# A change to a kernel

A Trainium2 kernel in Tile. Each change is traced through the code before it is run; then its result is given, and at the end why.

## The inputs

From the reference program:

~~~python
kernel_name = 'mk_sandwich_d1_jaxref_r4_36db59'
~~~

The reference program's inputs, by name, type and shape:

~~~text
L0_attn_x: float32 [8, 512, 512]
L0_attn_W_dkv: float32 [512, 128]
L0_attn_b_dkv: float32 [128]
L0_attn_W_dq: float32 [512, 128]
L0_attn_b_dq: float32 [128]
L0_attn_W_uk: float32 [128, 0]
L0_attn_b_uk: float32 [0]
L0_attn_W_uv: float32 [128, 512]
L0_attn_b_uv: float32 [512]
L0_attn_W_uq: float32 [128, 0]
L0_attn_b_uq: float32 [0]
L0_attn_W_qr: float32 [128, 512]
L0_attn_b_qr: float32 [512]
L0_attn_W_kr: float32 [512, 512]
L0_attn_b_kr: float32 [512]
L0_attn_W_o: float32 [512, 512]
L0_attn_b_o: float32 [512]
L0_ffn_SU_ug: float32 [512]
L0_ffn_SU_dp: float32 [2048]
L0_ffn_Wscale_ug: float32 [4096]
L0_ffn_Wscale_dp: float32 [512]
L0_ffn_W_up: float32 [2048, 512]
L0_ffn_W_gate: float32 [2048, 512]
L0_ffn_W_down: float32 [512, 2048]
~~~

## The kernel

This version passes the check below. Parts that the changes do not touch are left out, as marked.

~~~python
import math
from contextlib import ExitStack
import concourse.bass as bass
import concourse.tile as tile
from concourse import mybir
from concourse.bass import ds, ts
from concourse.masks import make_identity
from concourse._compat import with_exitstack
F32 = mybir.dt.float32
BF16 = mybir.dt.bfloat16
I32 = mybir.dt.int32
AF = mybir.ActivationFunctionType
ALU = mybir.AluOpType
AX = mybir.AxisListType
P = 128
NB, S, D = 8, 512, 512
DH, GH = 32, 4
NK = D // P
NT = S // P
INTER = 2048
NI = INTER // P
EPS = 1e-5
QSCALE = 1.0 / math.sqrt(DH)
C_BDKV, C_BDQ, C_BKR, C_BQR = 0, 1, 2, 6
# ... lines 25 to 45 left out
):
    nc = tc.nc
    PSUM = bass.MemoryType.PSUM
    const = ctx.enter_context(tc.tile_pool(name="const", bufs=1))
    stat = ctx.enter_context(tc.tile_pool(name="stat", bufs=12))
    dram = ctx.enter_context(tc.tile_pool(name="x1", bufs=1, space=bass.MemoryType.DRAM))
    x1d = [dram.tile([S, D], F32, name=f"x1d{b}", tag=f"x1d{b}") for b in range(NB)]
# ... lines 53 to 59 left out
    wsdp_bc = const.tile([P, D], F32, name="wsdp_bc")
    su = const.tile([P, NK, 1], F32, name="su")
    wsu = const.tile([P, NI], F32, name="wsu")
    bqs = const.tile([P, NK], F32, name="bqs")
    def scales():
        nc.vector.tensor_scalar_mul(bqs, pv[:, C_BQR : C_BQR + NK], QSCALE)
        nc.vector.tensor_scalar_mul(su[:, :, 0], pv[:, C_SU : C_SU + NK], 1.0 / math.sqrt(D))
# ... lines 67 to 70 left out
    qkv = ctx.enter_context(tc.tile_pool(name="a_qkv", bufs=2))
    xpool = ctx.enter_context(tc.tile_pool(name="a_x", bufs=1))
    xt_p = ctx.enter_context(tc.tile_pool(name="a_xt", bufs=2))
    def bn(dst, src, name):
        st = stat.tile([P, 6], F32, tag="st", name=f"st_{name}")
        nc.vector.bn_stats(out=st, in_=src)
        nc.vector.bn_aggr(out=dst, in_=st)
# ... lines 78 to 91 left out
    NP = NB // 2
# ... lines 93 to 97 left out
    wdd = dram.tile([P, NI * D], F32, name="wdd", tag="wdd")
    def room_of(u, name):
        pool, tag = (xpool, "x") if u % 3 == 0 else (xt_p, "xT")
        return pool.tile([P, NT, D], F32, tag=tag, name=name).rearrange("p t d -> p (t d)")
    def load_unit(p, i, what):
        t = room_of(units.index((p, i, what)), f"w_{p}_{i}_{what}")
        w = t.rearrange("p (s k m) -> p s k m", k=2, m=P)
        wt[p, i, what] = w
        for h in range(2):
            nc.sync.dma_start(
                out=w[:, 2 * h : 2 * h + 2].rearrange("p s k m -> p (s k) m"),
                in_=wsrc[what][:, ts(i + h * NH, P)].rearrange("(k p) m -> p k m", p=P),
# ... lines 110 to 116 left out
    rows = [(b, t) for b in range(NB) for t in range(NT)]
    room = {}
    xrow, xflat, xb = {}, {}, {}
    def in_load(j):
        b, t = rows[j]
        xrow[j] = room["xin"](f"xin_{b}_{t}")
        nc.sync.dma_start(out=xrow[j], in_=x1d[b][ts(t, P), :])
# ... lines 124 to 127 left out
    def in_shift(j):
        xr_, mv, rs = xrow[j]
        xrow[j] = xr_, rs, shift_of(mv, rs, 1, f"f{j}")
    def in_norm(j):
        xr_, rs, sh = xrow[j]
        nc.scalar.activation(xr_, xr_, AF.Identity, bias=sh[:, 0:1], scale=rs[:, 0:1])
        xrow[j] = xr_
    def in_step(j, had, n):
        if had:
            in_had(j)
            if j + 2 < n:
                in_shift(j + 2)
            return
        in_flip(j)
        if j + 3 < n:
            in_load(j + 3)
        if j + 1 < n:
            in_norm(j + 1)
        if j + 2 < n:
            in_stats(j + 2)
    def in_flip(j):
        ps = room["bank"](f"fxt_{j}").rearrange("p (k q) -> p k q", k=NK)
        for k in range(NK):
            nc.tensor.transpose(ps[:, k, :], xrow[j][:, ts(k, P)], ident)
        xflat[j] = room["flat"](f"xflat_{j}")
        nc.vector.tensor_mul(xflat[j], ps, su.to_broadcast([P, NK, P]))
    def in_had(j):
        b, t = rows[j]
        if t == 0:
            if b < 4:
                xb[b] = qkv.tile([P, NK, S], F32, tag=("kT", "qT")[b % 2], name=f"xb_{b}")
            else:
                xb[b] = home[b - 4] if b < 6 else xb[b - 6]
        ps = room["bank"](f"fxh_{j}").rearrange("p (k q) -> p k q", k=NK)
        nc.tensor.matmul(ps, lhsT=h128, rhs=xflat[j], start=True, stop=True)
# ... lines 163 to 169 left out
        d = xb[b][:, :, ts(t, P)]
# ... lines 171 to 173 left out
    def operand(p, k):
# ... lines 175 to 179 left out
        if p == 0 and k < 2:
            home.append(qkv.tile([P, NT, D], F32, tag="v", name=f"T{k + 1}"))
        if p == 0:
            o[f"T{k + 1}"] = home[k % 2][:, 2 * (k // 2) : 2 * (k // 2) + 2]
        else:
            b, half = [(0, 0), (0, 1), (1, 1), (1, 0)][k]
            o[f"T{k + 1}"] = xb[2 * p - 2 + b][:, 2 * half : 2 * half + 2]
        a, b = [(b12, b11), (b22, o.get("T1")), (b22, b12), (b21, o.get("T2"))][k]
        nc.vector.tensor_sub(o[f"T{k + 1}"], a, b)
    with ExitStack() as actx:
        wa = actx.enter_context(tc.tile_pool(name="wa", bufs=1))
        row = actx.enter_context(tc.tile_pool(name="a_row", bufs=4))
        cproj = actx.enter_context(tc.tile_pool(name="a_c", bufs=1))
        rp = actx.enter_context(tc.tile_pool(name="a_rope", bufs=3))
        pp = actx.enter_context(tc.tile_pool(name="a_p", bufs=1))
        fo = actx.enter_context(tc.tile_pool(name="a_fold", bufs=1))
        op = actx.enter_context(tc.tile_pool(name="a_o", bufs=2))
        sm = actx.enter_context(tc.tile_pool(name="a_sm", bufs=2))
        ps_s = actx.enter_context(tc.tile_pool(name="ps_s", bufs=3, space=PSUM))
        ps_o = actx.enter_context(tc.tile_pool(name="ps_o", bufs=1, space=PSUM))
        ps_f = actx.enter_context(tc.tile_pool(name="ps_f", bufs=1, space=PSUM))
        rdram = actx.enter_context(
            tc.tile_pool(name="rd", bufs=2, space=bass.MemoryType.DRAM)
        )
        actx.enter_context(tc.manual_schedule())
        xs, xr = {}, {}
        def load_x(b, by=1):
            xs[b] = xpool.tile([P, NT, D], F32, tag="x", name=f"x{b}")
            xv = x[b].rearrange("(c p) d -> p c d", p=P)
            for c in range(0, NT, by):
                nc.sync.dma_start(out=xs[b][:, c : c + by, :], in_=xv[:, c : c + by, :])
        def load_row(b, t):
            if b < NB - 1:
# ... lines 213 to 219 stand in the diff
        busy = ps_f.tile([P, S], F32, tag="f", name="busy")
        def keep_busy(n):
            for _ in range(n):
                nc.tensor.matmul(
                    busy[:, 0:P], lhsT=wsdp_bc[:, 0:P], rhs=wsdp_bc[:, P : 2 * P], start=True, stop=True
                )
        load_x(0)
        keep_busy(11)
        wdkv_sb = wa.tile([P, NK, P], F32, name="wdkv_sb")
        wdq_sb = wa.tile([P, NK, P], F32, name="wdq_sb")
        wkr_sb = wa.tile([P, NK, D], F32, name="wkr_sb")
        wuv_sb = wa.tile([P, D], F32, name="wuv_sb")
        wqr_sb = wa.tile([P, D], F32, name="wqr_sb")
        wo_sb = wa.tile([P, NK, D], F32, name="wo_sb")
        cs = wa.tile([P, 2, S], F32, name="cs")
        nc.sync.dma_start(out=wkr_sb, in_=wkr.rearrange("(k p) m -> p k m", p=P))
        nc.sync.dma_start(out=wdq_sb, in_=wdq.rearrange("(k p) m -> p k m", p=P))
        nc.sync.dma_start(out=wqr_sb, in_=wqr)
        nc.sync.dma_start(out=cs, in_=rope)
        ident_b = wa.tile([P, P], BF16, name="ident_b")
        ones_b = wa.tile([P, P], BF16, name="ones_b")
        ones_f = wa.tile([P, DH], F32, name="ones_f")
        bo3 = wa.tile([P, D], BF16, name="bo3")
        parts = []
        for i in range(2):
            parts.append(wa.tile([P, NT, GH, DH], BF16, name=f"parts{i}"))
        swap = [(i + DH // 2) % DH for i in range(DH)]
        xn, xT, cT, qT, kT, vv = {}, {}, {}, {}, {}, {}
        end = []
        def bank(wide, name):
            if wide or end:
                return ps_s.tile([P, 2, S], F32, tag="s", name=name)[:, 0, :]
            return ps_f.tile([P, S], F32, tag="f", name=name)
        made, small = [], []
        def out_bias_in():
            lin = row.tile([P, S], F32, tag="y", name="bo_in")
            nc.sync.dma_start(out=lin, in_=b_o.partition_broadcast(P))
# ... lines 257 to 262 left out
            made.append((lin, rep, repv))
        def out_bias():
            lin, rep, repv = made.pop()
            ps = bank(False, "ps_bo")
            for k in range(NK):
                nc.tensor.matmul(
                    ps, lhsT=repv[:, k, :], rhs=wo_sb[:, k, :], start=(k == 0), stop=(k == NK - 1)
                )
            nc.scalar.copy(rep, ps)
            small.append(lambda: nc.vector.tensor_add(lin, rep, lin))
            hi = row.tile([P, S], F32, tag="y", name="bo_hi")
            def upper_row():
                nc.vector.tensor_single_scalar(
                    hi.bitcast(I32), lin.bitcast(I32), -65536, op=ALU.bitwise_and
                )
            def keep(src, r):
                if r == 0:
                    nc.vector.tensor_scalar_mul(bo3, src, ident[:, 0:1])
                else:
                    nc.vector.scalar_tensor_tensor(
                        bo3, src, ident[:, r : r + 1], bo3, ALU.mult, ALU.add
                    )
            for r in range(2):
                small.append(upper_row)
                small.append(lambda r=r: keep(hi, r))
                small.append(lambda: nc.vector.tensor_sub(lin, lin, hi))
            small.append(lambda: keep(lin, 2))
        stats = {}
        def x_stats(b, t):
            if t == 0:
                stats[b] = stat.tile([P, NT, 2], F32, tag="mvx", name=f"mvx_{b}")
            bn(stats[b][:, t, :], xs[b][:, t, :], f"x{b}_{t}")
            if t == NT - 1:
                stats[b] = stats[b], inverse_std(stats[b], NT, f"x{b}")
# ... lines 297 to 299 left out
        def x_norm(b, t):
            rs, sh = stats[b]
            xn[b, t] = row.tile([P, D], F32, tag="xn", name=f"xn_{b}_{t}", bufs=3)
            nc.scalar.activation(
                xn[b, t], xs[b][:, t, :], AF.Identity, bias=sh[:, t : t + 1], scale=rs[:, t : t + 1]
            )
        def x_flip(b, t, wide=False):
            if t == 0:
                xT[b] = xt_p.tile([P, NK, S], F32, tag="xT", name=f"xT_{b}")
            ps = bank(wide, f"xt_{b}_{t}").rearrange("p (k q) -> p k q", k=NK)
            for k in range(NK):
                nc.tensor.transpose(ps[:, k, :], xn[b, t][:, ts(k, P)], ident)
            def leave():
                nc.scalar.copy(xT[b][:, :, ts(t, P)], ps)
            if wide:
                return leave
            leave()
        def compress(b, what, wide=False):
            w, col = {"ckv": (wdkv_sb, C_BDKV), "cq": (wdq_sb, C_BDQ)}[what]
            ps = bank(wide, f"ps_{what}_{b}")
            for k in range(NK):
                nc.tensor.matmul(
                    ps, lhsT=w[:, k, :], rhs=xT[b][:, k, :], start=(k == 0), stop=(k == NK - 1)
                )
            c = cproj.tile([P, S], F32, tag=what, name=f"{what}_{b}")
            nc.scalar.activation(c, ps, AF.Identity, bias=pv[:, col : col + 1])
            cT[b, what] = c
        def rotate(dst, ps, bias, scale, name, first=None, second=None):
            lin = rp.tile([P, S], F32, tag="lin", name=f"lin_{name}")
            nc.scalar.activation(lin, ps, AF.Identity, bias=bias, scale=scale)
            rotation(dst, lin, name, first, second)
        def rotation(dst, lin, name, first=None, second=None):
            def rest():
                rot = rp.tile([P, S], F32, tag="rot", name=f"rot_{name}", bufs=2)
                nc.vector.stream_shuffle(rot, lin, swap)
                (first or nc.gpsimd).tensor_mul(lin, lin, cs[:, 0, :])
                (second or nc.gpsimd).tensor_mul(rot, rot, cs[:, 1, :])
# ... lines 337 to 345 stand in the diff
            ps = bank(wide, f"ps_k_{b}_{g}")
            for k in range(NK):
                nc.tensor.matmul(
                    ps,
                    lhsT=wkr_sb[:, k, ts(g, P)],
                    rhs=xT[b][:, k, :],
                    start=(k == 0),
                    stop=(k == NK - 1),
                )
            rotate(
                kT[b][:, g, :], ps, pv[:, C_BKR + g : C_BKR + g + 1], 1.0, f"k{b}_{g}",
            )
        def query(b, g, wide=False):
            if g == 0:
                qT[b] = qkv.tile([P, NK, S], F32, tag="qT", name=f"qT_{b}")
            ps = bank(wide, f"ps_q_{b}_{g}")
            nc.tensor.matmul(
                ps, lhsT=wqr_sb[:, ts(g, P)], rhs=cT[b, "cq"], start=True, stop=True
            )
            rotate(
                qT[b][:, g, :], ps, bqs[:, g : g + 1], QSCALE, f"q{b}_{g}",
                *([nc.vector] * 2 if wide and b == g == 0 else []),
            )
        def value(b, t, wide=False):
            if t == 0:
                vv[b] = qkv.tile([P, NT, D], F32, tag="v", name=f"v_{b}")
            ps = bank(wide, f"ps_v_{b}_{t}")
            nc.tensor.matmul(
                ps, lhsT=cT[b, "ckv"][:, ts(t, P)], rhs=wuv_sb, start=True, stop=True
            )
            nc.scalar.copy(vv[b][:, t, :], ps)
        NF = D // 16
        folds = []
        def fold_load(n):
            w = fo.tile([P, NI, NF], F32, tag="w", name=f"fw_{n}", bufs=2)
            nc.sync.dma_start(
                out=w, in_=w_downT[:, ts(n, NF)].rearrange("(c p) m -> p c m", p=P)
            )
            folds.append((n, w))
        def fold(wide=False):
            n, w = folds.pop(0)
            ps = bank(wide, f"fd_{n}").rearrange("p (c m) -> p c m", c=NI)
            nc.tensor.matmul(ps, lhsT=h128, rhs=w, start=True, stop=True)
            z = fo.tile([P, NI, NF], F32, tag="z", name=f"fz_{n}")
            nc.scalar.copy(z, ps)
            fold_levels(n, w, z)
        def fold_levels(n, w, z):
            a = fo.tile([P, NI, NF], F32, tag="a", name=f"fa_{n}")
            def level(src, dst, h):
                sv = src.rearrange("p (a t b) n -> p a t (b n)", t=2, b=h)
                dv = dst.rearrange("p (a t b) n -> p a t (b n)", t=2, b=h)
                nc.vector.tensor_add(dv[:, :, 0, :], sv[:, :, 0, :], sv[:, :, 1, :])
                nc.vector.tensor_sub(dv[:, :, 1, :], sv[:, :, 0, :], sv[:, :, 1, :])
            def keep():
                nc.sync.dma_start(
                    out=wdd.rearrange("p (c m) -> p c m", c=NI)[:, :, ts(n, NF)], in_=w
                )
            levels.extend(
                [
                    lambda: level(z, a, 1),
                    lambda: level(a, z, 2),
                    lambda: level(z, a, 4),
                    lambda: level(a, w, 8),
                    keep,
                ]
            )
        levels = []
        HC = S // 2
        split_in_two = {}
        def half(h, ps, fn, b, what):
            cols = ts(h, HC)
            if fn is fold:
                n, w = folds[0]
                if h == 0:
                    split_in_two["z"] = fo.tile([P, NI, NF], F32, tag="z", name=f"fz_{n}")
                z = split_in_two["z"]
                blocks = ts(h, NI // 2)
                pv_ = ps.rearrange("p (c m) -> p c m", m=NF)
                nc.tensor.matmul(pv_, lhsT=h128, rhs=w[:, blocks, :], start=True, stop=True)
                def leave():
                    nc.scalar.copy(z[:, blocks, :], pv_)
                    if h == 1:
                        folds.pop(0)
                        fold_levels(n, w, z)
                return leave
            if fn is value:
                if what == h == 0:
                    vv[b] = qkv.tile([P, NT, D], F32, tag="v", name=f"v_{b}")
                nc.tensor.matmul(
# ... lines 435 to 440 stand in the diff
                w, bias = wkr_sb[:, :, ts(what, P)], pv[:, C_BKR + what : C_BKR + what + 1]
                if h == 0:
                    split_in_two["k"] = rp.tile([P, S], F32, tag="lin", name=f"lin_k{b}_{what}")
                dst = split_in_two["k"]
            else:
                w, col = {"ckv": (wdkv_sb, C_BDKV), "cq": (wdq_sb, C_BDQ)}[what]
                bias = pv[:, col : col + 1]
                if h == 0:
                    cT[b, what] = cproj.tile([P, S], F32, tag=what, name=f"{what}_{b}")
                dst = cT[b, what]
            for k in range(NK):
                nc.tensor.matmul(
                    ps, lhsT=w[:, k, :], rhs=xT[b][:, k, cols], start=k == 0, stop=k == NK - 1
                )
            def leave():
                nc.scalar.activation(dst[:, cols], ps, AF.Identity, bias=bias)
                if fn is key and h == 1:
                    rotation(kT[b][:, what, :], dst, f"k{b}_{what}")
            return leave
        brow, nms, pt, o_ps, o_sb, rec = {}, {}, {}, {}, {}, {}
        NG = NB * NK
        def row_max(n, qc):
            b, g = divmod(n, NK)
            if qc == 0:
                nms[n] = sm.tile([P, NT, GH], F32, tag="nm", name=f"nm_{n}")
            sp = [
                ps_s.tile([P, 2, S], F32, tag="s", name=f"s_{n}_{qc}_{h}") for h in range(2)
            ]
            for j in range(GH):
                rows = slice(j * DH, (j + 1) * DH)
                nc.tensor.matmul(
                    sp[j // 2][:, j % 2, :],
                    lhsT=qT[b][rows, g, ts(qc, P)],
# ... lines 474 to 495 left out
        def scores_t(n, c):
# ... lines 497 to 509 left out
            for j in range(GH):
                rows = slice(j * DH, (j + 1) * DH)
                nc.tensor.matmul(
                    sp[j // 2][:, j % 2, :],
                    lhsT=kT[b][rows, g, ts(c, P)],
                    rhs=qT[b][rows, g, :],
# ... lines 516 to 518 left out
            def weight(h):
                pt[n, c, h] = pp.tile(
                    [P, 2, S], F32, tag=f"p{c % 2}{h}", name=f"p_{n}_{c}_{h}", bufs=3 - c % 2
# ... lines 522 to 577 left out
        def divide(n):
            b, g = divmod(n, NK)
            if g == 0:
                oT[b] = op.tile([P, NK, S], F32, tag="oT", name=f"oT_{b}", bufs=1)
            nc.vector.tensor_mul(oT[b][:, g, :], o_sb[n], rec[n])
        def out_part(ps, b, qc, k):
            if k == 0:
                nc.tensor.matmul(ps, lhsT=ones_b, rhs=bo3, start=True, stop=False)
            nc.tensor.matmul(
                ps,
                lhsT=oT[b][:, k, ts(qc, P)],
# ... lines 589 to 592 left out
        def out_copy(ps, b, qc):
            ys[b, qc] = row.tile([P, D], F32, tag="y", name=f"y_{b}_{qc}")
            nc.scalar.copy(ys[b, qc], ps)
        def out_proj(b, qc):
            ps = bank(False, f"ps_y_{b}_{qc}")
# ... lines 598 to 600 left out
        def out_stats(b, qc):
# ... lines 602 to 604 left out
            if b < NB - 1:
# ... lines 606 to 609 left out
        def residual(b, qc):
            y, rs, sh = ys.pop((b, qc))
            nc.scalar.activation(y, y, AF.Identity, bias=sh[:, 0:1], scale=rs[:, 0:1])
            nc.gpsimd.tensor_add(y, xr[b, qc], y)
            ys[b, qc] = y
        def store(b, qc):
            nc.sync.dma_start(out=x1d[b][ts(qc, P), :], in_=ys.pop((b, qc)))
# ... lines 617 to 622 left out
        for t in range(NT):
            mv0.append(stat.tile([P, NT, 2], F32, tag="mvx", name=f"mvx_0_{t}"))
            bn(mv0[t][:, 0, :], xs[0][:, t, :], f"x0_{t}")
            norm0.append(inverse_std(mv0[t], 1, f"x0_{t}"))
# ... lines 627 to 630 left out
        for t in range(NT):
            xn[0, t] = row.tile([P, D], F32, tag="xn", name=f"xn_0_{t}", bufs=3)
            rs, sh = norm0[t]
            nc.scalar.activation(
                xn[0, t], xs[0][:, t, :], AF.Identity, bias=sh[:, 0:1], scale=rs[:, 0:1]
# ... lines 636 to 638 left out
            leaves.append(x_flip(0, t, True))
# ... lines 640 to 642 left out
        load_x(1, NT)
# ... lines 644 to 651 left out
        nc.vector.tensor_copy(ident_b, ident)
        for m in parts:
            nc.vector.memset(m, 0.0)
        key(0, 0, True)
        turn()
        compress(0, "cq", True)
        for t in range(NT - 1):
            x_stats(1, t)
        query(0, 0, True)
        turn()
        x_stats(1, NT - 1)
        key(0, 1, True)
        query(0, 1, True)
        turn()
        row_max(0, 0)
        row_max(0, 1)
        compress(0, "ckv", True)
        x_shift(1)
        row_max(0, 2)
        value(0, 0)
        value(0, 1, True)
        row_max(0, 3)
        for t in range(3):
            x_norm(1, t)
        key(0, 2)
        split(0)
        turn()
        row_max(1, 0)
        bias_rows(0)
        query(0, 2)
# ... lines 682 to 753 stand in the diff
        room["flat"] = lambda name: rp.tile([P, S], F32, tag="lin", name=name).rearrange(
            "p (k q) -> p k q", k=NK
        )
        room["a"] = room["flat"]
        room["z"] = lambda name: rp.tile([P, S], F32, tag="rot", name=name, bufs=2).rearrange(
            "p (k q) -> p k q", k=NK
        )
        room["bank"] = lambda name: bank(False, name)
# ... lines 762 to 771 stand in the diff
            if b > 0 and i - 2 in OUT:
                out_shift(b - 1, OUT[i - 2])
# ... lines 774 to 785 stand in the diff
            if b == NB - 1 and i == NK * NT - AHEAD + 1:
                end.append(True)
            second = scores_t(n, c)
# ... lines 789 to 802 stand in the diff
                bias_rows(n + 1)
                second()
            if c == 1 and n < NG - 1 or c == 3 and n < NG - 2:
                add_up(n, c)
            if n > NG - NK:
                if c == 1:
# ... lines 809 to 816 stand in the diff
            if u < NG * NT:
                row_max(*divmod(u, NT))
# ... lines 819 to 833 stand in the diff
            if b == NB - 2 and i == 8:
                for j in range(3):
                    in_load(j)
            elif b == NB - 2 and i == 11:
                in_stats(0)
                in_stats(1)
            elif b == NB - 2 and i == 13:
                in_shift(0)
                in_shift(1)
            elif b == NB - 2 and i == 14:
                in_norm(0)
            elif b == NB - 1 and 2 <= i < 5:
                load_unit(*units[i - 2])
            elif b == NB - 1 and 12 <= i:
# ... lines 848 to 856 stand in the diff
        weighed(NG - 1)
        b = NB - 1
        last = [
            ps_s.tile([P, 2, S], F32, tag="s", name=f"ps_y_{b}_{h}") for h in range(2)
        ]
        last = [last[qc // 2][:, qc % 2, :] for qc in range(NT)]
        while levels:
            levels.pop(0)()
        in_had(6)
        for k in range(NK):
            if k == 1:
                in_flip(7)
            elif k == 2:
                in_had(7)
                divide(NG - 2)
                sums(NG - 1, APART[NG - 1])
                divide(NG - 1)
            for qc in range(NT):
                out_part(last[qc], b, qc, k)
        for k in range(4):
            operand(0, k)
        for qc in range(NT):
            out_copy(last[qc], b, qc)
            out_stats(b, qc)
        for qc in range(NT):
            out_shift(b, qc)
        for qc in range(NT):
            y, rs, sh = ys.pop((b, qc))
            nc.vector.tensor_scalar(y, y, rs[:, 0:1], sh[:, 0:1], ALU.mult, ALU.add)
            nc.gpsimd.tensor_add(y, xr[b, qc], y)
            nc.gpsimd.dma_start(out=x1d[b][ts(qc, P), :], in_=y)
    fctx = ctx.enter_context(ExitStack())
    fctx.enter_context(tc.manual_schedule())
    fw = fctx.enter_context(tc.tile_pool(name="fw", bufs=1, reuse_waits="tile"))
    fs = fctx.enter_context(tc.tile_pool(name="fs", bufs=1, reuse_waits="tile"))
    ps_y = fctx.enter_context(tc.tile_pool(name="ps_y", bufs=1, space=PSUM, reuse_waits="tile"))
    ps_u = fctx.enter_context(tc.tile_pool(name="ps_u", bufs=4, space=PSUM, reuse_waits="tile"))
    def ubank(name):
        return ps_u.tile([P, S], F32, tag="u", name=name)
    room["xin"] = lambda name: fw.tile([P, D], F32, tag="xin", name=name, bufs=3)
# ... lines 897 to 903 left out
    def tt_tile(name):
        return fs.tile([P, 7 * P], F32, tag="tt", name=name, bufs=8)
    def pr_tile(name):
        return fs.tile([P, 2, S], F32, tag="pr", name=name, bufs=6)
# ... lines 908 to 959 left out
    psy0 = [ps_y.tile([P, D], F32, tag=f"y{t}", name=f"psy_0_{t}") for t in range(NT)]
# ... lines 961 to 963 left out
    wd_order = [f for b in range(NB - 1) for f in order_of(b)]
    wds = []
    def wd_load():
        if len(wds) < len(wd_order):
            t = fw.tile([P, D], F32, tag="wd", name=f"wd_{len(wds)}", bufs=3)
            nc.sync.dma_start(out=t, in_=wdd[:, ts(wd_order[len(wds)], D)])
            wds.append(t)
    wd_last = []
    def wd_load_last():
        n = len(wd_last)
        if n % 4 == 0:
            pool, tag = [(qkv, "kT"), (qkv, "qT"), (xt_p, "xT"), (xt_p, "xT")][n // 4]
            wd_home.append(
                xb[2 + n // 4] if n < 8 else pool.tile([P, NT, D], F32, tag=tag, name=f"wdl_{n // 4}")
            )
        wd_last.append(wd_home[-1][:, n % 4])
        nc.sync.dma_start(out=wd_last[n], in_=wdd[:, ts(order_of(NB - 1)[n], D)])
# ... lines 981 to 984 left out
    room["bank"] = ubank
    def product(p, i, what, n):
        w, rhs = wt[p, i, what], ops[p][OPERAND[n]]
        ps = ubank(f"{what}{n}_{p}_{i}")
# ... lines 989 to 994 left out
    def deep(p, i, n, gate, up, copied, place):
# ... lines 996 to 1000 left out
        def small(m):
# ... lines 1002 to 1004 left out
        if not inner:
            inner.extend(
                fs.tile([P, 2, HS], F32, tag="sig", name=f"inner{k}", bufs=4) for k in range(4)
            )
        turn = stream.index((p, i, n)) % 3
        m1, u2, m5, u3 = inner[0][:, 0], inner[0][:, 1], inner[1 + turn][:, 0], inner[1 + turn][:, 1]
        nc.scalar.copy(m1, small(1))
        nc.vector.tensor_add(gate[:, :HS], small(2), m1)
        place(1)
        nc.vector.tensor_add(u2, small(6), m1)
        nc.scalar.copy(m5, small(5))
        copied()
        place(2)
        nc.vector.tensor_add(u3, small(7), u2)
        nc.gpsimd.tensor_add(up[:, HS:], u3, m5)
        nc.vector.tensor_add(gate[:, HS:], small(3), u2)
        nc.gpsimd.tensor_add(gate[:, HS:], gate[:, HS:], m5)
        place(3)
        nc.vector.tensor_add(up[:, :HS], small(4), u3)
    gs = {}
    waiting = {b: [] for b in range(NB)}
# ... lines 1026 to 1029 left out
    def scale(b, f, c, s):
# ... lines 1031 to 1033 left out
        waiting[b].append((f, g, home, now[0]))
    def activate(s, c, f):
        nc.scalar.activation(s, c, AF.Silu, scale=pv[:, C_WSG + f : C_WSG + f + 1])
    def seven(p, i, what, filler, middle, hook):
        def use(c, b, half):
            f = i + half * NH
            if what == "g":
                gs[b, f] = fs.tile([P, S], F32, tag="sig", name=f"s_{b}_{f}", bufs=4)
                activate(gs[b, f], c, f)
            else:
                scale(b, f, c, gs.pop((b, f)))
# ... lines 1045 to 1073 left out
    def down_parts():
        b = turn_of[0]
        if b == NB - 1 or not waiting[b] or waiting[b][0][3] >= now[0]:
            return []
        f, g, home, _ = waiting[b].pop(0)
# ... lines 1079 to 1083 left out
        def part(t):
            if len(ys_) == t:
                ys_.append(ps_y.tile([P, D], F32, tag=f"y{t}", name=f"psy_{b}_{t}"))
            nc.tensor.matmul(
                ys_[t], lhsT=g[:, ts(t, P)], rhs=w, start=n == 0, stop=n == NI - 1
# ... lines 1089 to 1091 left out
            if t == NT - 1:
                free.append(home)
# ... lines 1094 to 1102 left out
    def finish(b, t, ps):
        if t == 0:
            fy[b] = fs.tile([P, NT, D], F32, tag="fy", name=f"fy_{b}")
# ... lines 1106 to 1109 left out
        mv = stat.tile([P, NT, 2], F32, tag="mvo", name=f"mvo_{b}", bufs=2)
        r, sr = [], []
        def residuals(t):
            for t in (t, t + 1):
                r.append(fs.tile([P, D], F32, tag=f"xres{t % 2}", name=f"xres_{b}_{t}"))
                nc.sync.dma_start(out=r[t], in_=x1d[b][ts(t, P), :])
        def norms(t):
            bn(mv[:, t, :], y[:, t], f"o{b}_{t}")
            if t == NT - 1:
                sr.append(inverse_std(mv, NT, f"o{b}"))
                residuals(0)
        def shift():
            sr.append(shift_of(mv, sr[0], NT, f"o{b}"))
        def close(t):
            rs, sh = sr
            nc.scalar.activation(
                y[:, t], y[:, t], AF.Identity, bias=sh[:, t : t + 1], scale=rs[:, t : t + 1]
            )
            nc.gpsimd.tensor_add(y[:, t], r[t], y[:, t])
            nc.sync.dma_start(out=out[b, ts(t, P), :], in_=y[:, t])
            if t == 1:
                residuals(2)
        for t in range(NT):
            ends.append(("vector", lambda t=t: norms(t)))
        ends.append(("vector", shift))
        for t in range(NT):
            ends.append(("scalar", lambda t=t: close(t)))
    def proceed(by=None):
        if ends and by in (None, ends[0][0]):
# ... lines 1139 to 1145 left out
    def prepare(p, i, n, at):
# ... lines 1147 to 1164 left out
        for kind in todo.get((i, n, at), ()):
            make(q, *kind)
    def make(q, kind, *which):
        if kind == "ops":
            ops[q] = {"B11": xb[2 * q][:, 0:2], "B21": xb[2 * q][:, 2:4], "B22": xb[2 * q + 1][:, 2:4]}
        elif kind == "tt":
            n, *k = which
            for k in k or range(3):
                deep_operand(q, n, k)
        elif kind == "T":
            operand(q, *which)
        else:
            deep_last(q, *which)
# ... lines 1178 to 1180 left out
    def pair(p, i, inputs):
        bA, bB = 2 * p, 2 * p + 1
        before = dict(rest_of)
# ... lines 1184 to 1189 left out
        def end(c, b, f):
            scale(b, f, c[:, 1], c[:, 0])
        def copied(n):
            if n in (1, 2, 6) and before:
                silu(*before[{1: "c22", 2: "c12", 6: "c21"}[n]])
            elif n == 5:
                silu(pr[2], bA, i)
            elif n in (7, 4):
                proceed("scalar")
            for fn in after.pop((n, 0), ()):
                fn()
        def place(n, at):
            if at in PARTS[n]:
                part()
            key = n, at
            if late and key in ((1, 2), (2, 2), (2, 3)):
                late.pop(0)()
            elif before and key in ((2, 2), (6, 3), (5, 1)):
                end(*before[{2: "c22", 6: "c12", 5: "c21"}[n]])
            elif key in ((6, 1), (6, 2)) and i > 0:
                nc.vector.tensor_add(pr[2][:, at - 1], pr[2][:, at - 1], pr[1][:, at - 1])
            elif key == (7, 1):
                end(pr[2], bA, i)
            elif key in ((1, 2), (7, 2), (4, 2)):
                proceed("vector")
            for fn in after.pop(key, ()):
                fn()
            prepare(p, i, n, at)
        after = {}
# ... lines 1219 to 1231 left out
        for n in ORDER:
            now[0] += 1
            q = stream.index((p, i, n))
# ... lines 1235 to 1245 left out
            pr[n] = new.get(n, new[1])
            deep(
                p, i, n, pr[n][:, 0], pr[n][:, 1], lambda n=n: copied(n), lambda at, n=n: place(n, at)
# ... lines 1249 to 1251 left out
            elif n == 6:
                add(6, 6, 1)
            elif n == 5:
                add(5, 5, 6)
            elif n == 7:
                add(6, 6, 7)
                add(7, 7, 5)
            elif n == 3:
                add(3, 3, 5)
            elif n == 4:
# ... lines 1262 to 1265 left out
    first = 2 * NT
    for _ in range(3):
        wd_load()
    for u, (p, i, what) in enumerate(units):
# ... lines 1270 to 1283 left out
        def middle():
            while steps:
                in_step(*steps.pop(0))
# ... lines 1287 to 1289 left out
        def hook(n):
            if sums and n != 1:
                sums.pop(0)()
            if u == 2 and n in (1, 2):
                in_stats(first + n - 1)
# ... lines 1295 to 1304 left out
            if n == 5 and len(steps) > 1:
                in_step(*steps.pop(0))
# ... lines 1307 to 1309 left out
        if u == 2:
            in_shift(first)
            in_shift(first + 1)
            in_norm(first)
        down()
    for p in range(1, NP):
        for i in range(NH):
            inputs = []
            if p + 1 < NP:
                for s in range(CUTS[i], CUTS[i + 1]):
                    inputs.append((2 * NT * (p + 1) + s // 2, s % 2, len(rows)))
# ... lines 1321 to 1324 left out
    for _ in range(8):
# ... lines 1326 to 1328 left out
    for k, (c, b, f) in rest_of.items():
        scale(b, f, c[:, 1], c[:, 0])
    b = NB - 1
    blocks = [g for _, g, _, _ in waiting[b]]
    assert order_of(b) == [f for f, _, _, _ in waiting[b]]
    def down_rows(ps, t, lo, hi):
        for n in range(lo, hi):
            nc.tensor.matmul(
                ps, lhsT=blocks[n][:, ts(t, P)], rhs=wd_last[n], start=n == 0, stop=n == NI - 1
            )
    def end_rows(ps, t, eng):
# ... lines 1340 to 1345 left out
        nc.scalar.activation(y, y, AF.Identity, bias=sh[:, 0:1], scale=rs[:, 0:1])
        eng.tensor_add(y, rest[t], y)
        nc.sync.dma_start(out=out[b, ts(t, P), :], in_=y)
# ... lines 1349 to 1351 left out
    ps = ubank("psz_0")
# ... lines 1353 to 1359 left out
    for t in range(NT):
        rest.append(fs.tile([P, D], F32, tag="sig", name=f"xres_{b}_{t}", bufs=4))
        nc.sync.dma_start(out=rest[t], in_=x1d[b][ts(t, P), :])
# ... lines 1363 to 1367 left out
        ps = following
# ... lines 1369 to 1384 left out
def kernel(**inputs):
# ... lines 1386 to 1389 left out
    at = lambda n: a["L0_attn_" + n]
    ff = lambda n: a["L0_ffn_" + n]
    packed = [at("b_dkv"), at("b_dq"), at("b_kr"), at("b_qr"), ff("SU_ug"), ff("SU_dp"), ff("Wscale_ug"), at("b_uv")]
    given = {
        "x": at("x"),
        "wdkv": at("W_dkv"),
        "wdq": at("W_dq"),
        "wkr": at("W_kr"),
        "wuv": at("W_uv"),
        "wqr": at("W_qr"),
        "wo": at("W_o"),
        "b_o": at("b_o"),
# ... lines 1402 to 1411 left out
    for name, v in given.items():
        v = np.ascontiguousarray(v)
        arrays[f"in_{name}"] = v
        args.append(
            nc.dram_tensor(f"in_{name}", v.shape, mybir.dt.from_np(v.dtype), kind="ExternalInput").ap()
        )
    args.append(nc.dram_tensor("out_0", (NB, S, D), F32, kind="ExternalOutput").ap())
# ... lines 1419 to 1422 left out
~~~

## The check

Each version is built for the chip and then run in the instruction-level simulator with its race detector on. The run must end, and the outputs must be finite and agree with the reference within bounds. A version can fail by a data race, a semaphore race, a deadlock, NaN or inf, wrong values, a read of memory that it has not written, or a refusal by the build. The simulator fills memory that was never written with NaN and refuses most reads of bytes that still belong to an earlier tile. Tile gives a tile its slot at its first write; tiles of one tag take their slots in the order in which the code first writes them, while other ready work may be reordered; a deadlock over slots is found when the kernel is built.

## Change 1, to the kernel above

~~~diff
--- before.py
+++ after.py
@@ -213,7 +213,7 @@
                 xr[b, t] = row.tile([P, D], F32, tag="xr", name=f"xr_{b}_{t}", bufs=2)
             else:
                 xr[b, t] = fo.tile(
-                    [P, D], F32, tag="wwza"[t], name=f"xr_{b}_{t}", bufs=2 - t // 2
+                    [P, D], F32, tag="wzaw"[t], name=f"xr_{b}_{t}", bufs=(2, 1, 1, 2)[t]
                 )
             nc.sync.dma_start(out=xr[b, t], in_=x[b, ts(t, P), :])
         nc.vector.memset(wsdp_bc, 1.0)
@@ -337,9 +337,11 @@
                 (first or nc.gpsimd).tensor_add(dst, lin, rot)
             turns.append(rest)
         turns = []
-        def turn():
+        def turn(one=False):
             while turns:
                 turns.pop(0)()
+                if one:
+                    return
         def key(b, g, wide=False):
             if g == 0:
                 kT[b] = qkv.tile([P, NK, S], F32, tag="kT", name=f"kT_{b}")
@@ -435,6 +437,22 @@
                     ps, lhsT=cT[b, "ckv"][:, ts(what, P)], rhs=wuv_sb[:, cols], start=True, stop=True
                 )
                 return lambda: nc.scalar.copy(vv[b][:, what, cols], ps)
+            if fn is query:
+                if what == h == 0:
+                    qT[b] = qkv.tile([P, NK, S], F32, tag="qT", name=f"qT_{b}")
+                if h == 0:
+                    split_in_two["q"] = rp.tile([P, S], F32, tag="lin", name=f"lin_q{b}_{what}")
+                dst = split_in_two["q"]
+                nc.tensor.matmul(
+                    ps, lhsT=wqr_sb[:, ts(what, P)], rhs=cT[b, "cq"][:, cols], start=True, stop=True
+                )
+                def leave():
+                    nc.scalar.activation(
+                        dst[:, cols], ps, AF.Identity, bias=bqs[:, what : what + 1], scale=QSCALE
+                    )
+                    if h == 1:
+                        rotation(qT[b][:, what, :], dst, f"q{b}_{what}")
+                return leave
             if fn is key:
                 if what == h == 0:
                     kT[b] = qkv.tile([P, NK, S], F32, tag="kT", name=f"kT_{b}")
@@ -682,72 +700,75 @@
         turn()
         row_max(1, 1)
         x_flip(1, 0)
-        BETWEEN = {
-            0: (x_flip, 1, 2), 1: (x_flip, 1, 3), 7: (query, 1, 0), 8: (query, 1, 1),
-            9: (query, 1, 2), 10: (query, 1, 3), 12: (x_flip, 2, 0), 13: (x_flip, 2, 1),
-        }
-        BEHIND = {7: (out_proj, -1, 0), 8: (out_proj, -1, 1), 9: (out_proj, -1, 2), 10: (out_proj, -1, 3)}
-        HALVES = {
-            15: ((value, 1, 1), (key, 1, 3)), 1: ((value, 0, 2), (compress, 1, "cq")),
-            3: ((value, 0, 3), (key, 1, 0)), 5: ((fold, 0, None), (key, 1, 1)),
-            11: ((fold, 0, None), (compress, 1, "ckv")), 13: ((value, 1, 0), (key, 1, 2)),
-        }
-        FIRST_BETWEEN = {
-            0: (x_flip, 1, 1), 1: (x_flip, 1, 2), 4: (x_flip, 1, 3), 9: (query, 1, 1),
-            10: (query, 1, 3), 12: (x_flip, 2, 0), 13: (x_flip, 2, 1),
-        }
-        FIRST_BEHIND = {
-            0: (value, 0, 2), 1: (key, 0, 3), 2: (query, 0, 3), 3: (value, 0, 3),
-            5: (compress, 1, "cq"), 6: (key, 1, 0), 7: (query, 1, 0), 9: (key, 1, 1),
-            11: (query, 1, 2), 12: (compress, 1, "ckv"),
-        }
+        plan = {}
+        def put(b, i, place, *work):
+            if len(work) == 1 or work[1] < NB:
+                plan.setdefault((NK * NT * b + i, place), []).append(work)
+        def both(b, i, small_, large):
+            large = large if large[1] < NB else None
+            small_ = small_ if len(small_) == 1 or small_[1] < NB else None
+            if large and small_:
+                for h in range(2):
+                    put(b, i + h, "behind", halves, 0, h, small_, large)
+            elif small_:
+                put(b, i, "behind", *small_)
+        def halves(_, h, small_, large):
+            ps = bank(False, f"ps_{large[0].__name__}_{large[1]}_{large[2]}_{h}")
+            both_ = [(*small_, None, None)[:3], large]
+            for leave in [half(h, ps[:, ts(n, HC)], *which) for n, which in enumerate(both_)]:
+                leave()
+        both(0, 0, (value, 0, 2), (key, 0, 3))
+        put(0, 2, "behind", query, 0, 3)
+        put(0, 3, "behind", value, 0, 3)
+        both(0, 4, (fold,), (compress, 1, "cq"))
+        both(0, 6, (query, 1, 0), (key, 1, 0))
+        put(0, 8, "behind", out_bias)
+        both(0, 9, (query, 1, 1), (key, 1, 1))
+        put(0, 11, "beside", query, 1, 2)
+        put(0, 11, "behind", compress, 1, "ckv")
+        both(0, 12, (value, 1, 0), (key, 1, 2))
+        put(0, 14, "beside", query, 1, 3)
+        put(0, 14, "behind", key, 1, 3)
+        for t in range(3):
+            put(0, 15 + t, "beside", value, 1, t + 1)
+        both(0, 15, (fold,), (compress, 2, "cq"))
+        for t, i in enumerate((0, 1, 4)):
+            put(0, i, "between", x_flip, 1, t + 1)
+        for t, i in enumerate((9, 12, 13, 16)):
+            put(0, i, "between", x_flip, 2, t)
+        for b in range(1, NB):
+            both(b, 1, (query, b + 1, 0), (key, b + 1, 0))
+            both(b, 3, (query, b + 1, 1), (compress, b + 1, "ckv"))
+            if b < NB - 1:
+                both(b, 5, (fold,), (key, b + 1, 1))
+            for t in range(NT):
+                put(b, 7 + t, "beside", value, b + 1, t)
+                put(b, 7 + t, "behind", out_proj, b - 1, t)
+            both(b, 11, (query, b + 1, 2), (key, b + 1, 2))
+            both(b, 13, (query, b + 1, 3), (key, b + 1, 3))
+            if b < NB - 1:
+                both(b, 15, (fold,), (compress, b + 2, "cq"))
+            for t, i in enumerate((8, 9, 12, 13)):
+                put(b, i, "between", x_flip, b + 2, t)
+        put(NB - 1, 3, "behind", fold)
+        put(NB - 1, 8, "beside", fold)
         OUT = {7: 0, 8: 1, 9: 2, 10: 3}
         APART = {n: (0, 2) for n in range(NG - NK, NG - 2)}
         APART[NG - 2], APART[NG - 1] = (0, 2, 3), (0, 1, 2, 3)
-        FOLDS = [4, 10, 15, NK * NT * (NB - 1) + 2]
-        READ = [0, 7, 12]
-        READ += [NK * NT * b + i for b in range(1, NB - 1) for i in (2, 8)]
-        READ.append(NK * NT * (NB - 1) - 1)
-        TWO = (7, 8, 9, 10, 15)
-        def halves(b, i):
-            for first, h in ((i, 0), ((i - 1) % (NK * NT), 1)):
-                if first not in HALVES or b == 0 and i < 13:
-                    continue
-                small_, large = HALVES[first]
-                d = -1 if first > i else 0
-                live = [
-                    (fn, b + n + d, what)
-                    for fn, n, what in (small_, large)
-                    if (b < NB - 1 if fn is fold else b + n + d < NB)
-                ]
-                if not live:
-                    return
-                if len(live) == 1:
-                    fn, *which = live[0]
-                    if h == 0:
-                        fn(*which)
-                    return
-                ps = bank(False, f"ps_{live[1][0].__name__}_{live[1][1]}_{live[1][2]}_{h}")
-                for leave in [half(h, ps[:, ts(n, HC)], *which) for n, which in enumerate(live)]:
-                    leave()
-        def piece(table, b, i, wide=False):
-            if b == 0 and table is BEHIND and i == 8:
-                out_bias()
-            pieces = table if b else FIRST_BETWEEN if table is BETWEEN else FIRST_BEHIND
-            if i in pieces:
-                fn, d, what = pieces[i]
-                if 0 <= b + d < NB:
-                    fn(b + d, what, *([True] if wide else []))
-            if table is BEHIND:
-                halves(b, i)
-            at = NK * NT * b + i
-            if at in FOLDS and (table is BETWEEN) == (i == 15 or b == NB - 1):
-                fold(wide)
-            if b == NB - 1 and (i, table is BEHIND) in ENTRY:
-                in_step(*ENTRY[i, table is BEHIND], 2 * NT)
+        READ = [1]
+        for b in range(NB - 1):
+            READ += [NK * NT * b + 12, NK * NT * (b + 1) + 2]
+        READ[-1] = NK * NT * (NB - 1)
+        READ.append(NK * NT * (NB - 1) + 4)
+        def piece(place, b, i):
+            for fn, *which in plan.get((NK * NT * b + i, place), ()):
+                fn(*which, *([True] if place == "beside" else []))
+            entry = i, {"between": False, "behind": True}.get(place)
+            if b == NB - 1 and entry in ENTRY:
+                in_step(*ENTRY[entry], 2 * NT)
         places = [
-            (0, False), (4, False), (4, True), (5, True), (6, True), (8, False), (10, False),
-            (11, True), (12, False), (12, True), (13, True), (14, True), (15, True),
+            (0, False), (1, True), (2, True), (4, False), (4, True), (5, True), (6, True),
+            (8, False), (11, True), (12, True), (13, True), (14, True), (15, True),
         ]
         ENTRY = {place: divmod(s, 2) for s, place in enumerate(places)}
         room["xin"] = lambda name: row.tile([P, D], F32, tag="xn", name=name, bufs=3)
@@ -762,10 +783,12 @@
         def early(b, i):
             if b > 0 and i - 3 in OUT:
                 residual(b - 1, OUT[i - 3])
-            if b + 2 < NB and i in (11, 12, 14):
-                x_norm(b + 2, (11, 12, 14).index(i))
-            if i == 0 and 0 < b + 1 < NB:
-                x_norm(b + 1, 3)
+            if b + 2 < NB and i in NORMS[b > 0]:
+                x_norm(b + 2, NORMS[b > 0].index(i))
+            if b == i == 0:
+                x_norm(1, 3)
+        NORMS = [(8, 11, 12, 14), (7, 8, 9, 11)]
+        STATS = [(3, 4, 5, 6), (1, 2, 3, 5)]
         def later(b, i):
             if b > 0 and i - 1 in OUT:
                 out_stats(b - 1, OUT[i - 1])
@@ -774,12 +797,14 @@
             if b > 0 and i - 5 in OUT:
                 store(b - 1, OUT[i - 5])
             if b + 2 < NB:
-                if i == 4:
-                    load_x(b + 2, NT)
-                elif 6 <= i < 10:
-                    x_stats(b + 2, i - 6)
-                elif i == 10:
+                if b == 0 and i == 1:
+                    load_x(2, NT)
+                elif i in STATS[b > 0]:
+                    x_stats(b + 2, STATS[b > 0].index(i))
+                elif i == STATS[b > 0][-1] + 1:
                     x_shift(b + 2)
+                elif i == 14 and b + 3 < NB:
+                    load_x(b + 3, NT)
         for t in range(NG * NT):
             n, c = divmod(t, NT)
             b, i = divmod(t, NK * NT)
@@ -789,14 +814,14 @@
             ends_group = c == NT - 1 and n + 1 < NG
             if not ends_group:
                 second()
-            turn()
+            turn(True)
             if c == 0 and n > 1:
                 invert(n - 2)
             if c == 3 and n > 1:
                 divide(n - 2)
             last_steps = t + AHEAD >= NG * NT
             if last_steps:
-                piece(BETWEEN, b, i)
+                piece("between", b, i)
             if t > 0:
                 weigh(*divmod(t - 1, NT))
             if ends_group:
@@ -809,8 +834,8 @@
                     sums(n - 1, APART[n - 1])
             elif c == 2 and n > 0:
                 sums(n - 1)
-            if not last_steps and (i not in TWO or b == NB - 1):
-                piece(BETWEEN, b, i)
+            if not last_steps:
+                piece("between", b, i)
             if c == 0 and n > 0:
                 weighed(n - 1)
             u = t + AHEAD
@@ -819,15 +844,17 @@
                 if u % NT == NT - 1:
                     split(u // NT)
             early(b, i)
-            turn()
+            turn(True)
             if c == 0 and 0 < n <= NG - NK:
                 add_pairs(n - 1)
             later(b, i)
             if b == 0 and i == 6:
                 out_bias_in()
-            if levels and (c > 0 or 0 < i and b < 1):
+            busy_dve = False
+            if levels and (c > 0 or b == NB - 1):
+                busy_dve = len(levels) % 5 != 1
                 levels.pop(0)()
-            if small:
+            if small and not busy_dve:
                 small.pop(0)()
             if t in READ:
                 fold_load(READ.index(t))
@@ -848,9 +875,8 @@
                 load_row(b, i - 12)
             elif b == NB - 1 and i in (8, 10):
                 combine(*units[i // 2 - 4][1:])
-            if i in TWO and b < NB - 1:
-                piece(BETWEEN, b, i, True)
-            piece(BEHIND, b, i)
+            piece("beside", b, i)
+            piece("behind", b, i)
             if n == NG - 1 and c == 2:
                 invert(NG - 2)
         weigh(NG - 1, NT - 1)
~~~

### Trace

1. Hunks in order.
 - `load_row`: last batch's tags become w, z, a, w in pool `fo`, bufs 2, 1, 1, 2.
 - `turn(one)`: pops one deferred rotation.
 - `half`: a `query` branch, new `lin` tile, possibly `qT`.
 - Tables replaced by `plan`, `put`, `both`, `halves`; new `READ`, `piece`, `places`.
 - `early`/`later`: `NORMS`, `STATS`, earlier `load_x`.
 - Main loop: `turn(True)` twice, new `busy_dve` gate on `small`, piece "beside" and "behind" at the end.

2. Bookkeeping of `plan`. `halves` is stored as `(halves, 0, h, small_, large)`; `work[1]` is 0, so `put` keeps it, and `piece` unpacks it into `halves(_, h, small_, large)`. `(fold,)` is padded to `(fold, None, None)`. At b = 7 both members have batch 8, so nothing is put. At b = 6 `compress` of batch 8 drops, leaving a whole `fold` at (6,15). The case of a live `large` with a dead `small_` never arises, since paired batches match or the small one is `fold`. Only "beside" passes `True`, and it carries only `value`, `query` and `fold`, which all take `wide`. Names resolve.

3. Lookahead. Six `row_max` calls precede the loop: (0,0) to (0,3), (1,0), (1,1). The loop continues at `u = t + AHEAD`, which fits AHEAD = 6; its definition is left out. Head n then has its first `row_max` at t = 4n - 6.

4. Does one pop per `turn(True)` leave a rotation too late? There are two pops per step. `key(0,3)` finishes its halves at t=1 and rotates at 2; `query(0,3)` is issued at 2, rotated at 3; `row_max(3,0)` is at 6. For batch 1, q0 and k0 finish at 7, both rotate at 8, needed at 10. q1/k1 finish at 10, rotate at 11, needed at 14. q2 rotates at 12, k2 at 14, needed at 18. q3/k3 rotate at 15, needed at 22. In a middle batch: group 0 rotates at i=3 (needed 10), q1 at 5 and k1 at 7 (needed 14), group 2 at 13, group 3 at 15. The writes precede the reads.

5. `lin` has three slots. A pair holds two from h=0 until its rotations, for example i=1 to 3, then one at 3 to 5, one at 5 to 7, two at 11 to 13 and two at 13 to 15. The pops run before the "behind" piece of the same step, so no allocation sits ahead of its release. `in_step` starts taking `lin` at (7,0), after the last rotation at (6,15).

6. The single-slot `cq` and `ckv`. `compress(1,"cq")` starts at 4, after `query(0,3)` at 2. `compress(2,"cq")` starts at 15, after `query(1,3)` at 14; later batches repeat this, halves at 13 and 14 then `cq` at 15. `compress(1,"ckv")` at 11 follows `value(0,3)` at 3; `compress(2,"ckv")` at 19 follows `value(1,3)` at 17.

7. Is `compress(2,"cq")` reading an unflipped part of `xT[2]`? `x_flip(2,t)` runs at 9, 12, 13, 16. Half 0 at 15 reads columns 0:256, written by t=0,1. Half 1 at 16 is "behind", and the flip at 16 is "between", earlier in the step. Closed by `cols = ts(h, HC)`. Slot of `xT[0]`: last read by `key(0,3)` at 1, reused at 9.

8. `x` has one slot. `load_x(2)` at t=1 follows `x_norm(1,3)` at t=0. Stats of batch 2 at 3 to 6, shift at 7, norms from 8; `load_x(3)` at 14 in `later` follows `x_norm(2,3)` in `early` at 14. For b≥1: stats 1, 2, 3, 5, shift 6, norms 7, 8, 9, 11, flips 8, 9, 12, 13. The three `xn` slots suffice; `in_load` at (6,8) comes after batch 7's flips in b=5.

9. `kT`, `qT`, `v`: batch b+1's keys first land at (b,3), after batch b-1's last `scores_t` at (b-1,15). `value(b+1,0)` at (b,7) follows `weigh` at (b,0). `value(1,1)` to `value(1,3)` at 15, 16, 17 precede `weigh` at 18, 19, 20. `in_had(0)`, now at (7,1), takes `kT[6]`'s slot, last read at (6,15).

10. Fold inventory. READ is 1, 12, 18, 28, ..., 108, 112, 116: sixteen loads. Folds: two in b=0, two in each of b=1..6, two in b=7: sixteen. Each load precedes its use (1→4, 12→15, 108→111, 112→115, 116→120).

11. Single-slot `z`, `a` and double `w`. Fold 3 pushes levels at 32, popped at 33, 34, 35, 37, 38; z is last used at 35, and fold 4's z is first written at 37. At the tail, fold 13 is pushed at 111 and popped 112 to 116; its `keep` at 116 stands before the load of fold 15 in that step, which needs that `w` slot. Fold 14's z comes at 115, after the pop at 114. Its own levels run 117 to 121; fold 15's z comes at 120, after 119. Fold 15's levels run 122 to 126.

12. `load_row(7,t)` is at 124 to 127. Row 0 takes the `w` freed at 121. Row 1 takes `z`, last used at 124, at 125. Row 2 takes `a`, last used at 125, at 126. Row 3 takes the `w` whose `keep` is issued at 126, at 127. Each is 512 fp32, as are the fold tiles.

13. Does `busy_dve` delay `bo3` too long? `out_bias` at 8 appends eight items. Fold 0's levels pop at 6, 7, 9, 10, 11; steps 9 and 10 are busy, 11 has length 1. Items go at 11, 12, 13, 14, 15, 16. Fold 1's levels pop at 17, 18, 19, 21, 22: item 7 goes at 20 (c=0), item 8 at 22, where `len(levels) % 5` is 1. `out_proj(0,0)` first reads `bo3` at 23. Closed with one step to spare; the `y` slots are released too.

14. PSUM. `halves` puts two groups in disjoint 256-column halves of one `f` bank. The small group is one start/stop matmul, completed before the other opens; the Trainium skill says `first_mm` clears bits, not data, so the first result survives. "beside" takes an `s` tile after `row_max` has issued its reads, and frees it inside the function. From (7,11) `bank` returns `s`; the late entries are all "behind", after `second()`.

15. ENTRY has thirteen places in increasing order, so flips and hads alternate and end at flip 6, meeting the later `in_had(6)`.

16. Forecast: no fault found. The riskiest accesses are `bo3` at 23, closed by the small item at 22, and the last rows in `z`, `a`, `w`, closed by the pops at 124 to 126. The version should pass.

Verdict before the run: it passes the check (chance of passing: 88 in 100).

### Result

The version passed the check. It also gave the right result on a Trainium2 chip.

## Why change 1 passed

A near version deadlocked:

~~~text
DeadlockException: Deadlock detected!
Tile xr_7_1_7662 (needed by I-7663, InstDMACopy from kernel.py::218) is waiting for a slot of tag 'w' of pool 'a_fold' (bufs=2); all of that tag's slots are held by fw_15_7137, xr_7_0_7604.
If the tiles on a line above must be live at the same time, raise bufs= for their tag or give some of them another tag.
  line 1445, in kernel: with tile.TileContext(nc) as tc:
~~~

From that version to this one:

~~~diff
--- before.py
+++ after.py
@@ -214,5 +214,5 @@
             else:
                 xr[b, t] = fo.tile(
-                    [P, D], F32, tag="wwza"[t], name=f"xr_{b}_{t}", bufs=2 - t // 2
+                    [P, D], F32, tag="wzaw"[t], name=f"xr_{b}_{t}", bufs=(2, 1, 1, 2)[t]
                 )
             nc.sync.dma_start(out=xr[b, t], in_=x[b, ts(t, P), :])
~~~

The change delays the last fold: `put(NB - 1, 8, "beside", fold)` queues fold 15's five levels at t=120. Fold 14's `keep` pops at 121, so fold 15's run at 122 to 126. `level(z, a, 4)` pops at 124, `level(a, w, 8)` at 125 and `keep`, the last reader of `fw_15`, at 126. `load_row` runs at 124 to 127, after each step's pop.

`"wzaw"[t]` follows those releases: row 0 takes the `w` freed at 121, row 1 `z` after 124, row 2 `a` after 125, row 3 the `w` freed at 126.

The near version keeps `"wwza"[t]`. Row 1 then asks for a second `w` at 125, one step before `keep`. The message names exactly that: `xr_7_1` waits for tag `w`, held by `fw_15` and `xr_7_0`. Likely the cycle closes because `keep` comes later in the code, on the same `nc.sync` queue as the waiting load.

In the original kernel `"wwza"` was safe because the last fold ran at t=114 and its `keep` popped at 122, before any row load. The rule, from the message and the code: where both stand on the same queue, kept in code order, the work that releases a slot must be placed before the write that needs it.

The trace in hindsight. The forecast was right. Steps 11 and 12 decided it: recounted, fold 15's pops are 122 to 126 and the rows at 124 to 127 take `w`, `z`, `a`, `w` after each release. The near version's message confirms those two steps: the second `w` is not free at 125. Step 13's tight count also holds: eight items at 11 to 16, 20 and 22, read at 23. Step 3, and the (7,11) switch in step 14, rest on AHEAD = 6, inferred because its definition is left out. The passing run settles, for the simulator, the open doubts about single-slot `cq`, `x` and the shared banks; the separate chip run also gave the right result.

To carry over. When a change moves the last work that uses a pool's tags, list the step of each tile's last reader and check that every later tile reusing those tags, in code order, is first written after the release it needs.
